# A change to a kernel

A Trainium2 kernel in raw Bass. Each change is traced through the code before it is run; then its result is given, and at the end why.

## The inputs

From the reference program:

~~~python
kernel_name = 'mk_vit_tower_d1_tok_img768_r4_ecd18a'
~~~

The reference program's inputs, by name, type and shape:

~~~text
x: float32 [2, 32, 128, 128]
L0_tok_conv_w: float32 [128, 32, 8, 8]
L0_tok_conv_b: float32 [128]
L0_tok_ln1_g: float32 [2, 128]
L0_tok_ln1_b: float32 [2, 128]
L0_tok_qkv_w: float32 [2, 128, 1536]
L0_tok_out_w: float32 [2, 512, 128]
L0_tok_out_b: float32 [2, 128]
L0_tok_ln2_g: float32 [2, 128]
L0_tok_ln2_b: float32 [2, 128]
L0_tok_ff1_w: float32 [2, 128, 512]
L0_tok_ff1_b: float32 [2, 512]
L0_tok_ff2_w: float32 [2, 512, 128]
L0_tok_ff2_b: float32 [2, 128]
L0_tok_lnf_g: float32 [128]
L0_tok_lnf_b: float32 [128]
L0_tok_head_w: float32 [128, 192]
L0_tok_head_b: float32 [192]
L0_attn_W_qkv: float32 [192, 576]
L0_attn_W_out: float32 [192, 192]
L0_attn_b_out: float32 [192]
L0_ffn_w_fc: float32 [768, 192]
L0_ffn_b_fc: float32 [768]
L0_ffn_w_proj: float32 [192, 768]
L0_ffn_b_proj: float32 [192]
L0_ffn_alpha_e: float32 [3]
L0_ffn_alpha_r: float32 [3]
~~~

## The kernel

This version passes the check below. Parts that the changes do not touch are left out, as marked.

~~~python
from contextlib import ExitStack
import numpy as np
import concourse.bass as bass
from concourse import mybir
F32 = mybir.dt.float32
F32R = mybir.dt.float32r
ALU = mybir.AluOpType
ACT = mybir.ActivationFunctionType
AX_X = mybir.AxisListType.X
P = 128
IMAGES, LAYERS = 2, 2
CHANNELS, SIDE, PATCH = 32, 128, 8
TOKENS = (SIDE // PATCH) ** 2
TILES = TOKENS // P
D = 128
KCONV = CHANNELS * PATCH * PATCH // P
# ... lines 17 to 21 left out
E = 192
EC = 96
ECH = E // EC
EA, EB = 128, 64
HG = 6
KVW = EC + HG
H3, D3 = 12, 16
HMAX = 768
HC = HMAX // P
EMBED, RATIO = (96, 144, 192), (2, 3, 4)
MIX = len(EMBED) * len(RATIO)
SEG = 48
HSEG, ESEG = HMAX // SEG, E // SEG
# ... lines 35 to 37 left out
for _name, _n in (("conv_b", 1), ("ln1_g", LAYERS), ("ln1_b", LAYERS), ("ln2_g", LAYERS), ("ln2_b", LAYERS),
                  ("ff1_b", LAYERS * FC), ("lnf_g", 1), ("lnf_b", 1), ("b_fc", HC)):
    COL[_name] = (sum(n for _, n in COL.values()), _n)
NCOL = sum(n for _, n in COL.values())
ROW, _at = {}, 0
for _name, _n in (("out_b", LAYERS * D), ("ff2_b", LAYERS * D), ("head_b", E), ("b_out", E), ("b_proj", E)):
    ROW[_name] = _at
# ... lines 45 to 54 stand in the diff
            return ctx.enter_context(nc.sbuf_tensor(name, shape, dt))
        def sem(name):
            return ctx.enter_context(nc.semaphore(name))
        def per_image(name, shape, dt=F32):
            return [sb(f"{name}{i}", shape, dt) for i in range(IMAGES)]
        def parts(name, shape):
            return sb(f"{name}_hi", shape, F32R), sb(f"{name}_lo", shape, F32R)
        small_sb = sb("small_sb", [P, P + KVW + NCOL])
        ident = small_sb[:, 0:P]
        headmask = small_sb[0:EC, P:P + KVW]
# ... lines 65 to 71 stand in the diff
        qkvw = [sb(f"qkvw{l}", [P, 3 * INNER]) for l in range(LAYERS)]
        qkw_parts = [parts(f"qkw{l}", [P, 2 * INNER]) for l in range(LAYERS)]
        ff1w_parts = [parts(f"ff1w{l}", [P, FF]) for l in range(LAYERS)]
        aqkvw = sb("aqkvw", [P, ECH, 3 * E])
        fcw = sb("fcw", [P, ECH, HMAX])
        aqkvw_parts = parts("aqkvw", [P, ECH, 3 * E])
        fcw_parts = parts("fcw", [P, ECH, HMAX])
        restw = [sb(f"restw{l}", [P, PAIRS * D + FF + FC * D]) for l in range(LAYERS)]
        rows_sb = sb("rows_sb", [P, NROW])
        mix_sb = sb("mix_sb", [MIX, HMAX + E + EB + HSEG + ESEG + 2])
# ... lines 82 to 87 left out
        ones = sb("ones", [P, E])
# ... lines 89 to 95 left out
        projb = sb("projb", [P, E])
# ... lines 97 to 104 left out
        def bias_row(name, n=0, width=D):
            at = ROW[name] + n * width
            return rows_sb[:, at:at + width]
# ... lines 108 to 111 left out
        stats = per_image("stats", [P, TILES, 9])
# ... lines 113 to 123 left out
        rksum = per_image("rksum", [P, PAIRS])
        nqmax = per_image("nqmax", [P, TILES, HEADS])
        qsum = per_image("qsum", [P, TILES, HEADS])
# ... lines 127 to 132 stand in the diff
        ykey = sb("ykey", [P, INNER])
        ctxbd = sb("ctxbd", [P, PAIRS, P])
        cw = sb("cw", [P, PAIRS, D])
        hid = sb("hid", [P, FC, TOKENS])
        spare = embed_sb[:].rearrange("p c n -> p (c n)")
# ... lines 138 to 145 left out
        hid3 = [patches1_sb[:, HC * i:HC * (i + 1), :] for i in range(IMAGES)]
# ... lines 147 to 150 left out
        qT3 = [patches1_sb[0:EC, IMAGES * HC + ECH * i:IMAGES * HC + ECH * (i + 1), :] for i in range(IMAGES)]
        attT3 = [qkvw[0][0:EC, i * ECH * TOKENS:(i + 1) * ECH * TOKENS].rearrange("p (c t) -> p c t", c=ECH)
                 for i in range(IMAGES)]
        outs_at = att_at + IMAGES * TILES * E
# ... lines 155 to 160 stand in the diff
        TURN1_BANK = [bank[4], bank[2], bank[3], bank[2]]
        TURN2_BANK = [bank[4], bank[6], bank[7], bank[4]]
        Q_BANK = [(bank[7], bank[1]), (bank[4], bank[3]), (bank[5], bank[1]), (bank[6], bank[2])]
        K_BANK = [(bank[5], bank[4]), (bank[6], bank[1]), (bank[3], bank[0]), (bank[3], bank[5])]
        KT_BANK = [(bank[2], bank[1]), (bank[0], bank[6]), (bank[4], bank[7]), (bank[5], bank[1])]
        QT_BANK = [(bank[5], bank[7]), (bank[0], bank[5]), (bank[3], bank[0]), (bank[7], bank[0])]
        ATT_BANK = [(bank[4], bank[3]), (bank[3], bank[7]), (bank[2], bank[2]), (bank[5], bank[2])]
        FF1_BANK = [(bank[4], bank[7]), (bank[0], bank[5]), (bank[4], bank[2]), (bank[5], bank[3])]
        FF2_BANK = [(bank[3], bank[0]), (bank[6], bank[4]), (bank[0], bank[7]), (bank[5], bank[4])]
        YK_BANK = [bank[4], bank[1], bank[4], bank[4]]
        CTX_BANK = [bank[7], bank[2], bank[0], bank[6]]
        CW_BANK = [bank[2], bank[6], bank[3], bank[3]]
# ... lines 173 to 176 left out
        TURN4_BANK = [bank[3], bank[5]]
        TURN4_REST_BANK = [bank[4], bank[1]]
        V3_BANK = [bank[3], bank[0]]
        CTX3_BANK = [bank[1], bank[6]]
        Q3_BANK = [bank[6], bank[3]]
        NUM3_BANK = [bank[1], bank[6]]
        AT3_BANK = [bank[5], bank[1]]
        ATT3_BANK = [bank[2], bank[7]]
        QK3_BANK = [(bank[5], bank[1]), (bank[3], bank[7])]
# ... lines 186 to 195 stand in the diff
            sem(n) for n in ("centred3", "centred_last", "coefficients_ready", "context3_done", "context3_ready", "context_block_ready_act",))
        context_block_ready_dve, context_done, context_out_done, context_scaled_ready, conv_done, denominator3_ready = (
            sem(n) for n in ("context_block_ready_dve", "context_done", "context_out_done", "context_scaled_ready", "conv_done", "denominator3_ready",))
        deviation1_ready, deviation2_ready, deviation3_ready, deviation4_ready, deviation_last_ready, fc3_done = (
            sem(n) for n in ("deviation1_ready", "deviation2_ready", "deviation3_ready", "deviation4_ready", "deviation_last_ready", "fc3_done",))
        ff1_done, ff1_weight_low, ff2_done, ff_in_high, ff_in_low, ff_in_ready = (
            sem(n) for n in ("ff1_done", "ff1_weight_low", "ff2_done", "ff_in_high", "ff_in_low", "ff_in_ready",))
        gelu3_ready, gelu_ready, h_and_proj_bias, h_mid, h_ready, head_done = (
            sem(n) for n in ("gelu3_ready", "gelu_ready", "h_and_proj_bias", "h_mid", "h_ready", "head_done",))
        head_in_ready, high3, high4, inverse3_ready, k_done, k_exp_ready = (
            sem(n) for n in ("head_in_ready", "high3", "high4", "inverse3_ready", "k_done", "k_exp_ready",))
        k_inverse_ready, k_max_ready, k_tokens_act, k_tokens_dve, k_turned, key_weight_high = (
            sem(n) for n in ("k_inverse_ready", "k_max_ready", "k_tokens_act", "k_tokens_dve", "k_turned", "key_weight_high",))
        key_weight_low0, keys_of_y_done, keys_of_y_ready_act, keys_of_y_ready_dve, last_turned, low3 = (
            sem(n) for n in ("key_weight_low0", "keys_of_y_done", "keys_of_y_ready_act", "keys_of_y_ready_dve", "last_turned", "low3",))
        low4, mean1_ready, mean2_ready, mean3_ready, mean4_ready, mean_last_ready = (
            sem(n) for n in ("low4", "mean1_ready", "mean2_ready", "mean3_ready", "mean4_ready", "mean_last_ready",))
        moments1_done, moments2_done, moments3_done, moments4_done, moments_done, moments_last_done = (
            sem(n) for n in ("moments1_done", "moments2_done", "moments3_done", "moments4_done", "moments_done", "moments_last_done",))
        normalised2, normalised4, numerators3_done, out3_done, out_ready, phi3_exp_ready = (
            sem(n) for n in ("normalised2", "normalised4", "numerators3_done", "out3_done", "out_ready", "phi3_exp_ready",))
        phi3_plus_one_ready, phi3_ready, proj3_done, proj_masks_ready, q3_columns, q3_turned = (
            sem(n) for n in ("phi3_plus_one_ready", "phi3_ready", "proj3_done", "proj_masks_ready", "q3_columns", "q3_turned",))
        q_columns_act, q_done, q_exp_ready, q_inverse_ready, q_max_ready, q_normalised = (
            sem(n) for n in ("q_columns_act", "q_done", "q_exp_ready", "q_inverse_ready", "q_max_ready", "q_normalised",))
        q_shifted, q_sum_ready, q_turned, qk3_done, query_weight_high, rest_high3 = (
            sem(n) for n in ("q_shifted", "q_sum_ready", "q_turned", "qk3_done", "query_weight_high", "rest_high3",))
        rest_high4, turned3, turned4, v3_done, v3_ready, x_and_ff2_bias = (
            sem(n) for n in ("rest_high4", "turned3", "turned4", "v3_done", "v3_ready", "x_and_ff2_bias",))
        x_mid, x_new, x_ready, xn_turned, y_high, y_low = (
# ... lines 226 to 231 stand in the diff
        @block.sync
        def _(sp):
            def load(dst, src, name):
                sp.dma_start(dst, src).then_inc(loaded[name], 16)
            def load_embed(n):
                at = slice(CONV_AT[n], CONV_AT[n + 1])
                sp.dma_start(embed_sb[:, at, :], embed0[:, at, :]).then_inc(loaded_embed[n], 16)
            def load_patches(n):
                at = slice(PATCH_AT[n], PATCH_AT[n + 1])
                sp.dma_start(patches1_sb[:, at, :], patches1[:, at, :]).then_inc(loaded_patches[n], 16)
# ... lines 242 to 260 stand in the diff
            load(restw[0][:], rest_w[0], "rest0")
            load(qkvw[1][:], qkv_w[1], "qkv1")
            load(restw[1][:], rest_w[1], "rest1")
            load(fcw[:], fc_w, "fc")
            load(projw[:], proj_w, "proj")
            load(aoutw[:], aout_w, "aout")
# ... lines 267 to 275 left out
        def _(pe):
            def warm_up(dst, n):
                for _ in range(n):
                    mm = nc.tensor.matmul(dst[:, 0:E], ones[:, 0:P], ones[:], start=True, stop=True)
                return mm
            def conv(i, first, last):
                for c in range(first, last):
                    for t in range(TILES):
# ... lines 284 to 295 stand in the diff
                return mm
            def turn3(dst, dst_rest, src):
                for t in range(TILES):
                    nc.tensor.transpose(dst[:, t * P:(t + 1) * P], src[:, t, 0:EA], ident)
                    mm = nc.tensor.transpose(dst_rest[0:EB, t * P:(t + 1) * P], src[:, t, EA:E], ident)
                return mm
            def q_high(s, t):
                l, i = divmod(s, IMAGES)
                for part in range(2):
                    mm = nc.tensor.matmul(Q_BANK[s][t][:], yT_hi[i][:, t * P:(t + 1) * P],
                                          qkw_parts[l][part][:, 0:INNER], start=(part == 0), stop=False)
                return mm
            def q_low(s, t):
                l, i = divmod(s, IMAGES)
                return nc.tensor.matmul(Q_BANK[s][t][:], yT_lo[i][:, t * P:(t + 1) * P],
                                        qkw_parts[l][0][:, 0:INNER], start=False, stop=True)
            def k_high(s, c):
                l, i = divmod(s, IMAGES)
                for part in range(2):
                    mm = nc.tensor.matmul(K_BANK[s][c // 2][:, (c % 2) * TOKENS:(c % 2 + 1) * TOKENS],
# ... lines 316 to 318 left out
            def k_low(s, c):
                l, i = divmod(s, IMAGES)
                return nc.tensor.matmul(K_BANK[s][c // 2][:, (c % 2) * TOKENS:(c % 2 + 1) * TOKENS],
                                        qkw_parts[l][0][:, INNER + c * P:INNER + (c + 1) * P], yT_lo[i][:],
                                        start=False, stop=True)
            def turn_k(s, t, half):
                for c in (2 * half, 2 * half + 1):
                    mm = nc.tensor.transpose(KT_BANK[s][t][:, c * P:(c + 1) * P], kexp[:, c, t * P:(t + 1) * P], ident)
                return mm
            def turn_q(s, t):
                for c in range(PAIRS):
                    mm = nc.tensor.transpose(QT_BANK[s][t][:, c * P:(c + 1) * P], qn[:, t, c * P:(c + 1) * P], ident)
# ... lines 331 to 334 left out
            def context(s, half):
                for p in (2 * half, 2 * half + 1):
                    at = 2 * INNER + p * P
                    mm = nc.tensor.matmul(CTX_BANK[s][:, p * P:(p + 1) * P], qkvw[s // IMAGES][:, at:at + P],
                                          ykey[:, p * P:(p + 1) * P], start=True, stop=True)
                return mm
            def context_out(s):
                for p in range(PAIRS):
                    mm = nc.tensor.matmul(CW_BANK[s][:, p * D:(p + 1) * D], ctxbd[:, p, :], outw(s // IMAGES, p),
                                          start=True, stop=True)
                return mm
            def attend(s, t, half):
                for c in (2 * half, 2 * half + 1):
                    mm = nc.tensor.matmul(ATT_BANK[s][t][:, 0:D], qT[:, t, c * P:(c + 1) * P], cw[:, c, :],
                                          start=(c == 0), stop=(c == PAIRS - 1))
                return mm
            def ff1_high(s, c):
                l, i = divmod(s, IMAGES)
                for part in range(2):
                    mm = nc.tensor.matmul(FF1_BANK[s][c // 2][:, (c % 2) * TOKENS:(c % 2 + 1) * TOKENS],
# ... lines 355 to 361 left out
            def ff2(s, c):
                for t in range(TILES):
                    mm = nc.tensor.matmul(FF2_BANK[s][t][:, 0:D], hid[:, c, t * P:(t + 1) * P],
# ... lines 365 to 371 left out
            def mix_proj_masks():
                for c in range(HC):
                    at = c * (ESEG + 1)
                    mm = nc.tensor.matmul(MIX_BANK[1][:, at:at + ESEG + 1], mask_h[:, c * P:(c + 1) * P],
# ... lines 376 to 379 left out
            def head(i, t):
                return nc.tensor.matmul(HEAD_BANK[i][:, t * E:(t + 1) * E], yT[i][:, t * P:(t + 1) * P], headw[:],
                                        start=True, stop=True)
            def rows192(dst, i, t, at, stages):
                tile = slice(t * P, (t + 1) * P)
                if "high" in stages:
                    nc.tensor.matmul(dst, yT3_hi[i][:, tile], aqkvw_parts[0][:, 0, at], start=True, stop=False)
                    mm = nc.tensor.matmul(dst, yT3_hi[i][:, tile], aqkvw_parts[1][:, 0, at], start=False, stop=False)
                if "low" in stages:
                    nc.tensor.matmul(dst, yT3_lo[i][:, tile], aqkvw_parts[0][:, 0, at], start=False, stop=False)
                    nc.tensor.matmul(dst, yT3_rest[i][:, tile], aqkvw_parts[0][:, 1, at], start=False, stop=False)
                    mm = nc.tensor.matmul(dst, yT3_rest[i][:, tile], aqkvw_parts[1][:, 1, at], start=False, stop=True)
# ... lines 392 to 398 left out
            def context3(i):
                for c in range(ECH):
                    for t in range(TILES):
                        mm = nc.tensor.matmul(CTX3_BANK[i][0:EC, c * KVW:(c + 1) * KVW],
# ... lines 403 to 405 left out
            def turn_heads(dst, src):
                for t in range(TILES):
                    for c in range(ECH):
                        at = c * TOKENS + t * P
                        mm = nc.tensor.transpose(dst[0:EC, at:at + P], src[:, t, c * EC:(c + 1) * EC], ident)
                return mm
            def numerators3(i):
                for t in range(TILES):
                    for c in range(ECH):
                        at = (t * ECH + c) * KVW
                        mm = nc.tensor.matmul(NUM3_BANK[i][:, at:at + KVW], qT3[i][:, c, t * P:(t + 1) * P],
                                              kv3[i][:, c, :], start=True, stop=True)
                return mm
            def attend3(i, t):
                for c in range(ECH):
                    mm = nc.tensor.matmul(ATT3_BANK[i][:, t * E:(t + 1) * E], attT3[i][:, c, t * P:(t + 1) * P],
# ... lines 422 to 432 left out
                return nc.tensor.matmul(PROJ3_BANK[i][t][:, 0:E], hid3[i][:, c, t * P:(t + 1) * P], projw[:, c, :],
                                        start=(c == 0), stop=(c == HC - 1))
            pe.wait_ge(consts_set, 1)
# ... lines 436 to 481 stand in the diff
            pe.wait_ge(q_normalised, 1)
            turn_q(0, 0).then_inc(q_turned, 1)
            pe.wait_ge(k_tokens_dve, 1)
# ... lines 485 to 487 left out
            pe.wait_ge(y_ready, 4)
# ... lines 489 to 493 left out
            pe.wait_ge(loaded["v0"], 16)
            context(0, 0).then_inc(context_done, 1)
            pe.wait_ge(y_low, 2)
            k_low(1, 0).then_inc(k_done, 1)
            k_high(1, 1)
            k_high(1, 2)
            k_low(1, 1).then_inc(k_done, 1)
            k_low(1, 2).then_inc(k_done, 1)
# ... lines 502 to 504 left out
            k_low(1, 3).then_inc(k_done, 1)
            q_high(1, 0)
            q_low(1, 0).then_inc(q_done, 1)
            q_high(1, 1)
            q_low(1, 1).then_inc(q_done, 1)
            pe.wait_ge(context_block_ready_act, 1)
            pe.wait_ge(context_block_ready_dve, 1)
            pe.wait_ge(loaded["rest0"], 16)
            context_out(0).then_inc(context_out_done, 1)
            pe.wait_ge(q_normalised, 2)
# ... lines 515 to 517 left out
            pe.wait_ge(k_exp_ready, 8)
# ... lines 519 to 836 left out
        def _(dve):
# ... lines 838 to 841 left out
            def mean_and_variance(i, t, of):
                return nc.vector.bn_aggr(mv[i][:, t, :], of[i][:, t, :])
# ... lines 844 to 867 left out
            def qk_low_part(l, half):
                at = slice(half * INNER, (half + 1) * INNER)
                return low_part(qkw_parts[l][1][:, at], qkvw[l][:, at], qkw_parts[l][0][:, at])
# ... lines 871 to 877 left out
            def q_max(s, t):
                return nc.vector.tensor_reduce(nqmax[s % IMAGES][:, t, :], by_head(Q_BANK[s][t][:]), AX_X, ALU.max,
                                               negate=True)
# ... lines 881 to 890 left out
            def evict(dst, src):
                return nc.vector.tensor_copy(dst, src)
# ... lines 893 to 948 left out
            nc.vector.memset(ones[:], 1.0).then_inc(consts_set, 1)
            nc.vector.memset(minus_half[:], -0.5).then_inc(consts_set, 1)
            for i in range(IMAGES):
                nc.vector.memset(stats[i][:, :, 6:8], 0.0).then_inc(consts_set, 1)
                nc.vector.memset(stats[i][:, :, 8:9], D * EPS_LN).then_inc(consts_set, 1)
# ... lines 954 to 957 left out
            nc.vector.memset(aqkvw_parts[1][EB:P, 1, :].bitcast(F32), 0.0).then_inc(consts_set, 1)
            nc.vector.memset(fcw_parts[1][EB:P, 1, :].bitcast(F32), 0.0).then_inc(consts_set, 1)
            dve.wait_ge(conv_done, 1)
            moments(0, 0, CONV_BANK[0][0][:, 0:D]).then_inc(moments_done, 1)
            dve.wait_ge(consts_set, 15)
            dve.wait_ge(moments_done, 1)
# ... lines 964 to 993 stand in the diff
            dve.wait_ge(consts_set, 1)
            dve.wait_ge(loaded["mix"], 16)
            mixing_coefficients().then_inc(coefficients_ready, 1)
            dve.wait_ge(q_max_ready, 2)
# ... lines 998 to 1001 left out
            q_inverse_sum(0, 0).then_inc(q_inverse_ready, 1)
            dve.wait_ge(conv_done, 3)
            moments(1, 0, CONV_BANK[1][0][:, 0:D]).then_inc(moments_done, 1)
            dve.wait_ge(k_turned, 2)
            evict(ktok[:, 0, :], KT_BANK[0][0][:]).then_inc(k_tokens_dve, 1)
            dve.wait_ge(moments_done, 3)
            mean_and_variance(1, 0, stats).then_inc(mean1_ready, 1)
            dve.wait_ge(mean1_ready, 3)
            dve.wait_ge(x_ready, 3)
            centre_and_gain(1, 0).then_inc(centred1, 1)
            dve.wait_ge(conv_done, 4)
            moments(1, 1, CONV_BANK[1][1][:, 0:D]).then_inc(moments_done, 1)
            widen_offset()
            dve.wait_ge(moments_done, 4)
            mean_and_variance(1, 1, stats).then_inc(mean1_ready, 1)
            dve.wait_ge(x_ready, 4)
            dve.wait_ge(mean1_ready, 4)
            centre_and_gain(1, 1).then_inc(centred1, 1)
            dve.wait_ge(deviation1_ready, 2)
            scale_and_offset(1, 0).then_inc(y_ready, 1)
            dve.wait_ge(centred1, 4)
            scale_and_offset(1, 1).then_inc(y_ready, 1)
# ... lines 1024 to 1058 left out
            q_inverse_sum(1, 1).then_inc(q_inverse_ready, 1)
            add_attention(0, 0).then_inc(x_mid, 1)
            dve.wait_ge(attention_done, 4)
            add_attention(0, 1).then_inc(x_mid, 1)
            dve.wait_ge(x_mid, 1)
            moments(0, 0, x[0][:, 0, :]).then_inc(moments2_done, 1)
            dve.wait_ge(x_mid, 2)
            moments(0, 1, x[0][:, 1, :]).then_inc(moments2_done, 1)
            dve.wait_ge(moments2_done, 1)
            mean_and_variance(0, 0, stats).then_inc(mean2_ready, 1)
            dve.wait_ge(moments2_done, 2)
            mean_and_variance(0, 1, stats).then_inc(mean2_ready, 1)
# ... lines 1071 to 1076 left out
            normalise(0, 0, x, D).then_inc(normalised2, 1)
            normalise(0, 1, x, D).then_inc(normalised2, 1)
# ... lines 1079 to 1081 left out
            add_attention(1, 0).then_inc(x_mid, 1)
            dve.wait_ge(x_mid, 3)
            moments(1, 0, x[1][:, 0, :]).then_inc(moments2_done, 1)
            dve.wait_ge(attention_done, 8)
            add_attention(1, 1).then_inc(x_mid, 1)
            dve.wait_ge(moments2_done, 3)
            mean_and_variance(1, 0, stats).then_inc(mean2_ready, 1)
            dve.wait_ge(x_mid, 4)
            moments(1, 1, x[1][:, 1, :]).then_inc(moments2_done, 1)
            dve.wait_ge(moments2_done, 4)
            mean_and_variance(1, 1, stats).then_inc(mean2_ready, 1)
            dve.wait_ge(deviation2_ready, 2)
            normalise(1, 0, x, D).then_inc(normalised2, 1)
            normalise(1, 1, x, D).then_inc(normalised2, 1)
# ... lines 1096 to 1101 stand in the diff
            moments(0, 0, x[0][:, 0, :]).then_inc(moments1_done, 1)
            dve.wait_ge(x_new, 2)
            moments(0, 1, x[0][:, 1, :]).then_inc(moments1_done, 1)
            dve.wait_ge(moments1_done, 1)
            mean_and_variance(0, 0, stats).then_inc(mean1_ready, 1)
            dve.wait_ge(moments1_done, 2)
            mean_and_variance(0, 1, stats).then_inc(mean1_ready, 1)
            dve.wait_ge(mean1_ready, 5)
            centre_and_gain(2, 0).then_inc(centred1, 1)
            dve.wait_ge(deviation1_ready, 3)
            dve.wait_ge(centred1, 5)
            scale_and_offset(2, 0).then_inc(y_ready, 1)
            centre_and_gain(2, 1).then_inc(centred1, 1)
            dve.wait_ge(centred1, 6)
            scale_and_offset(2, 1).then_inc(y_ready, 1)
# ... lines 1117 to 1122 stand in the diff
            moments(1, 0, x[1][:, 0, :]).then_inc(moments1_done, 1)
            dve.wait_ge(x_new, 4)
            moments(1, 1, x[1][:, 1, :]).then_inc(moments1_done, 1)
            dve.wait_ge(moments1_done, 3)
            mean_and_variance(1, 0, stats).then_inc(mean1_ready, 1)
            dve.wait_ge(moments1_done, 4)
            mean_and_variance(1, 1, stats).then_inc(mean1_ready, 1)
            dve.wait_ge(mean1_ready, 7)
            centre_and_gain(3, 0).then_inc(centred1, 1)
            dve.wait_ge(k_done, 10)
            k_max(2, 0).then_inc(k_max_ready, 1)
            dve.wait_ge(mean1_ready, 8)
            centre_and_gain(3, 1).then_inc(centred1, 1)
            dve.wait_ge(deviation1_ready, 4)
            dve.wait_ge(centred1, 7)
            scale_and_offset(3, 0).then_inc(y_ready, 1)
            dve.wait_ge(centred1, 8)
            scale_and_offset(3, 1).then_inc(y_ready, 1)
            dve.wait_ge(k_done, 12)
            k_max(2, 1).then_inc(k_max_ready, 1)
            q_max(2, 0).then_inc(q_max_ready, 1)
            dve.wait_ge(y_high, 4)
            low_part(yT_lo[1][:], TURN1_BANK[3][:, 0:TOKENS], yT_hi[1][:]).then_inc(y_low, 1)
            dve.wait_ge(q_max_ready, 5)
            q_shift(2, 0).then_inc(q_shifted, 1)
            dve.wait_ge(k_done, 14)
            k_max(3, 0).then_inc(k_max_ready, 1)
            q_max(2, 1).then_inc(q_max_ready, 1)
            dve.wait_ge(k_turned, 10)
            evict(ktok[:, 0, :], KT_BANK[2][0][:]).then_inc(k_tokens_dve, 1)
            dve.wait_ge(k_done, 16)
# ... lines 1154 to 1156 left out
            dve.wait_ge(q_max_ready, 6)
            q_shift(2, 1).then_inc(q_shifted, 1)
            dve.wait_ge(q_sum_ready, 5)
            q_inverse_sum(2, 0).then_inc(q_inverse_ready, 1)
# ... lines 1161 to 1380 left out
        def _(act):
            def evict(dst, src):
                return nc.scalar.activation(dst, src, ACT.Copy)
# ... lines 1384 to 1387 left out
            def k_exp(s, c):
                i = s % IMAGES
                return nc.scalar.activation(kexp[:, c, :], K_BANK[s][c // 2][:, (c % 2) * TOKENS:(c % 2 + 1) * TOKENS],
                                            ACT.Exp, bias=nkmax[i][:, c:c + 1], accum_out=ksum[i][:, c:c + 1])
# ... lines 1392 to 1411 left out
            def phi3_plus_one(i, t):
                return nc.scalar.activation(qk3p[i][:, t, :], QK3_BANK[i][t][:, 0:2 * E], ACT.Identity,
                                            bias=ones[:, 0:1], scale=rstd[i][:, t:t + 1])
            def v3_to_sbuf(i, t):
                return nc.scalar.activation(v3[i][:, t, :, 0:EC],
                                            V3_BANK[i][:, t * E:(t + 1) * E].rearrange("p (n e) -> p n e", e=EC),
                                            ACT.Copy, scale=rstd[i][:, t:t + 1])
# ... lines 1419 to 1424 stand in the diff
            evict(x[0][:, 1, :], CONV_BANK[0][1][:, 0:D]).then_inc(x_ready, 1)
            act.wait_ge(loaded["qkv0k"], 16)
            evict(qkw_parts[0][0][:, INNER:2 * INNER], qkvw[0][:, INNER:2 * INNER]).then_inc(key_weight_high, 1)
            act.wait_ge(loaded["qkv0q"], 16)
# ... lines 1429 to 1451 stand in the diff
            evict(yT_hi[1][:], TURN1_BANK[1][:, 0:TOKENS]).then_inc(y_high, 1)
            act.wait_ge(keys_of_y_ready_dve, 1)
            evict(ykey[:, 256:512], YK_BANK[0][:, 256:512]).then_inc(keys_of_y_ready_act, 1)
            act.wait_ge(loaded["qkv1"], 16)
            evict(qkw_parts[1][0][:, INNER:2 * INNER], qkvw[1][:, INNER:2 * INNER]).then_inc(key_weight_high, 1)
            evict(qkw_parts[1][0][:, 0:INNER], qkvw[1][:, 0:INNER]).then_inc(query_weight_high, 1)
            act.wait_ge(k_max_ready, 3)
            k_exp(1, 0).then_inc(k_exp_ready, 1)
            k_exp(1, 1).then_inc(k_exp_ready, 1)
# ... lines 1461 to 1465 left out
            k_exp(1, 2).then_inc(k_exp_ready, 1)
            k_exp(1, 3).then_inc(k_exp_ready, 1)
# ... lines 1468 to 1476 left out
            evict(ktok[:, 1, :], KT_BANK[1][1][:]).then_inc(k_tokens_act, 1)
# ... lines 1478 to 1482 left out
            act.wait_ge(loaded["rest1"], 16)
# ... lines 1484 to 1637 left out
        def _(pool):
# ... lines 1639 to 1642 left out
            def qk_low_part(l, half):
                at = slice(half * INNER, (half + 1) * INNER)
                return low_part(qkw_parts[l][1][:, at], qkvw[l][:, at], qkw_parts[l][0][:, at])
            def add_row(i, row):
                return nc.gpsimd.tensor_tensor(xb[i][:], x[i][:], row.unsqueeze(1).to_broadcast([P, TILES, D]),
                                               ALU.add)
            def add_row3(i, row):
                return nc.gpsimd.tensor_tensor(hb[i][:], h[i][:], row.unsqueeze(1).to_broadcast([P, TILES, E]),
                                               ALU.add)
            def normalise_q(s, t):
                return nc.gpsimd.tensor_tensor(
                    qn[:, t, :].rearrange("p (h d) -> p h d", h=HEADS), q[:, t, :].rearrange("p (h d) -> p h d", h=HEADS),
                    rqsum[s % IMAGES][:, t, :].unsqueeze(2).to_broadcast([P, HEADS, DH]), ALU.mult)
# ... lines 1656 to 1659 left out
            def mix_fc(c):
                view = fcw[:, c, :].rearrange("p (s n) -> p s n", n=SEG)
                return nc.gpsimd.tensor_tensor(view, view, fc_mix[:, c, :].unsqueeze(2).to_broadcast([P, HSEG, SEG]),
                                               ALU.mult)
            def mix_proj():
                for c in range(HC):
                    view = projw[:, c, :].rearrange("p (s n) -> p s n", n=SEG)
                    last = nc.gpsimd.tensor_tensor(view, view,
                                                   proj_mix[:, c, 0:ESEG].unsqueeze(2).to_broadcast([P, ESEG, SEG]),
                                                   ALU.mult)
                return last
# ... lines 1671 to 1683 stand in the diff
            pool.wait_ge(query_weight_high, 2)
            qk_low_part(1, 0)
            qk_low_part(1, 1)
            low_part(aqkvw_parts[1][:, 0, :], aqkvw[:, 0, :], aqkvw_parts[0][:, 0, :])
            pool.wait_ge(loaded["fc"], 16)
            mix_fc(0)
            add_row(1, bias_row("out_b", 0))
            pool.wait_ge(q_inverse_ready, 3)
            normalise_q(1, 0).then_inc(q_normalised, 1)
            pool.wait_ge(q_inverse_ready, 4)
# ... lines 1694 to 1713 stand in the diff
            pool.wait_ge(q_inverse_ready, 5)
            normalise_q(2, 0).then_inc(q_normalised, 1)
            add_row(0, bias_row("out_b", 1))
            pool.wait_ge(q_inverse_ready, 6)
            normalise_q(2, 1).then_inc(q_normalised, 1)
            low_part(ff1w_parts[1][1][:], ff1w(1), ff1w_parts[1][0][:]).then_inc(ff1_weight_low, 1)
            mix_biases()
            add_row(1, bias_row("out_b", 1))
            pool.wait_ge(q_inverse_ready, 7)
            normalise_q(3, 0).then_inc(q_normalised, 1)
            pool.wait_ge(q_inverse_ready, 8)
            normalise_q(3, 1).then_inc(q_normalised, 1)
# ... lines 1726 to 1729 left out
            add_row(0, bias_row("ff2_b", 1)).then_inc(x_and_ff2_bias, 1)
# ... lines 1731 to 1736 left out
            add_row(1, bias_row("ff2_b", 1)).then_inc(x_and_ff2_bias, 1)
# ... lines 1738 to 1740 left out
            add_row3(0, bias_row("b_out", 0, E))
            pool.wait_ge(mean_last_ready, 4)
            inverse_deviation(1).then_inc(deviation_last_ready, 1)
            pool.wait_ge(mean3_ready, 4)
            inverse_deviation(1).then_inc(deviation3_ready, 1)
            low_part(fcw_parts[1][:, 0, :], fcw[:, 0, :], fcw_parts[0][:, 0, :])
# ... lines 1747 to 1755 stand in the diff
def _rows192(w):
    return np.stack([w[0:EA], np.concatenate([w[EA:E], w[EA:E]])], axis=1)
def kernel(**inputs):
    import concourse.bacc as bacc
    from concourse.bass_utils import run_bass_kernel_spmd
    a = {k: np.asarray(v) for k, v in inputs.items()}
    T = "L0_tok_"
# ... lines 1763 to 1766 left out
    embed0 = _chunks(np.concatenate([convT, xt[0]], axis=1), P)
    patches1 = _chunks(xt[1], P)
    cols = [a[T + "conv_b"][None]]
    cols += [a[T + n] for n in ("ln1_g", "ln1_b", "ln2_g", "ln2_b")]
    cols += [a[T + "ff1_b"].reshape(LAYERS * FC, P), a[T + "lnf_g"][None], a[T + "lnf_b"][None],
             a["L0_ffn_b_fc"].reshape(HC, P)]
    headmask = np.zeros((P, KVW), np.float32)
    headmask[:EC, :EC] = np.kron(np.eye(HG, dtype=np.float32), np.ones((D3, D3), np.float32))
# ... lines 1775 to 1781 stand in the diff
                            _chunks(a[T + "ff2_w"][l], P).reshape(P, -1)], axis=1) for l in range(LAYERS)]
    mask_h = np.array([[u < r * e for u in range(HMAX)] for e in EMBED for r in RATIO], np.float32)
    mask_e = np.array([[u < e for u in range(E)] for e in EMBED for r in RATIO], np.float32)
# ... lines 1785 to 1791 stand in the diff
        "head_w": a[T + "head_w"], "aqkv_w": _rows192(a["L0_attn_W_qkv"]),
        "aout_w": _chunks(a["L0_attn_W_out"], EC),
    }
    host = {k: np.ascontiguousarray(v) for k, v in host.items()}
# ... lines 1796 to 1798 left out
    build(nc, out=out, **args)
# ... lines 1800 to 1802 left out
~~~

## The check

Each version is built for the chip and then run in the instruction-level simulator with its race detector on. The run must end, and the outputs must be finite and agree with the reference within bounds. A version can fail by a data race, a semaphore race, a deadlock, NaN or inf, wrong values, a read of memory that it has not written, or a refusal by the build. The simulator fills memory that was never written with NaN and refuses most reads of bytes that still belong to an earlier tile.

## Change 1, to the kernel above

~~~diff
--- before.py
+++ after.py
@@ -45,10 +45,9 @@
     _at += _n
 NROW = _at
 GROW = 2 * D
-CONV_AT = (0, 1, 2, 4, 6, 8, 10, 12, 14, 15, KCONV)
+CONV_AT = (0, 1, 4, 6, 8, 10, 12, 14, KCONV)
 PATCH_AT = (0, 4, 8, KCONV)
-CONV_PIECES = len(CONV_AT) - 1
-def build(nc, small, convb, norm_rows0, norm_rows1, embed0, patches1, qkv_w, rest_w, rows, mix, fc_w, proj_w,
+def build(nc, small, first_row, norm_rows1, embed0, patches1, qkv_w, rest_w, rows, mix, fc_w, proj_w,
           head_w, aqkv_w, aout_w, out):
     with ExitStack() as ctx:
         def sb(name, shape, dt=F32):
@@ -65,7 +64,6 @@
         def col(name, n=0):
             at = P + KVW + COL[name][0] + n
             return small_sb[:, at:at + 1]
-        convb_sb = sb("convb_sb", [1, D])
         norm_rows_sb = [sb(f"norm_rows_sb{l}", [P, GROW]) for l in range(LAYERS)]
         embed_sb = sb("embed_sb", [P, KCONV, D + TOKENS])
         patches1_sb = sb("patches1_sb", [P, KCONV, TOKENS])
@@ -127,6 +125,7 @@
         rqsum = per_image("rqsum", [P, TILES, HEADS])
         kexp = sb("kexp", [P, PAIRS, TOKENS])
         ktok = sb("ktok", [P, TILES, INNER])
+        first_row_sb = ktok[0:1, 0, 0:D + GROW]
         q = sb("q", [P, TILES, INNER])
         qn = sb("qn", [P, TILES, INNER])
         qT = sb("qT", [P, TILES, INNER])
@@ -155,6 +154,7 @@
         outs = [spare[:, outs_at + i * TILES * E:outs_at + (i + 1) * TILES * E].rearrange("p (t n) -> p t n", t=TILES)
                 for i in range(IMAGES)]
         bank = [ctx.enter_context(nc.psum_tensor(f"bank{i}", [P, 512], F32)) for i in range(8)]
+        FIRST_ROWS_BANK = bank[2]
         HROW_BANK = bank[6]
         CONV_BANK = [(bank[1], bank[5]), (bank[3], bank[6])]
         MIX_BANK = [bank[7], bank[0]]
@@ -186,10 +186,9 @@
         PROJ3_BANK = [(bank[0], bank[3]), (bank[4], bank[5])]
         FC3_BANK = [(bank[3], bank[2], bank[6]), (bank[5], bank[0], bank[0])]
         loaded = {n: sem(f"loaded_{n}") for n in (
-            "aout", "aqkv", "cb", "fc", "head", "mix", "proj", "qkv0k", "qkv0q", "qkv1", "rest0", "rest1",
-            "rg", "rows", "small", "v0")}
-        loaded_embed = [sem(f"loaded_embed{n}") for n in range(CONV_PIECES)]
-        loaded_patches = [sem(f"loaded_patches{n}") for n in range(len(PATCH_AT) - 1)]
+            "aout", "aqkv", "first_row", "fc", "head",
+            "mix", "proj", "qkv0k", "qkv0q", "qkv1", "rest0", "rest1",
+            "rows", "small", "v0")}
         aqkv_weight_high, attention3_columns, attention3_ready, attention3_turned, attention_done, centred1 = (
             sem(n) for n in ("aqkv_weight_high", "attention3_columns", "attention3_ready", "attention3_turned", "attention_done", "centred1",))
         centred3, centred_last, coefficients_ready, context3_done, context3_ready, context_block_ready_act = (
@@ -226,6 +225,10 @@
             sem(n) for n in ("x_mid", "x_new", "x_ready", "xn_turned", "y_high", "y_low",))
         y_ready, y_turned = (
             sem(n) for n in ("y_ready", "y_turned",))
+        loaded_embed = [sem(f"loaded_embed{n}") for n in range(len(CONV_AT) - 1)]
+        loaded_patches = [sem(f"loaded_patches{n}") for n in range(len(PATCH_AT) - 1)]
+        first_rows_done, first_rows_ready, query_weight_low0 = (
+            sem(n) for n in ("first_rows_done", "first_rows_ready", "query_weight_low0"))
         consts_set = sem("consts_set")
         stored = sem("stored")
         block = ctx.enter_context(nc.Block())
@@ -242,19 +245,18 @@
             def store(i, t):
                 sp.dma_start(out[i, :, t, :], outs[i][:, t, :]).then_inc(stored, 16)
             load_embed(0)
-            load(convb_sb[:], convb, "cb")
-            for n in range(1, CONV_PIECES):
+            load(first_row_sb, first_row, "first_row")
+            for n in range(1, len(CONV_AT) - 1):
                 load_embed(n)
+            load_patches(0)
             load(qkvw[0][:, INNER:2 * INNER], qkv_w[0][:, INNER:2 * INNER], "qkv0k")
-            load(norm_rows_sb[0][:], norm_rows0.to_broadcast([P, GROW]), "rg")
             load(small_sb[:], small, "small")
-            load_patches(0)
             load(qkvw[0][:, 0:INNER], qkv_w[0][:, 0:INNER], "qkv0q")
             load_patches(1)
-            load_patches(2)
+            load(mix_sb[:], mix, "mix")
             load(headw[:], head_w, "head")
             load(aqkvw[:], aqkv_w, "aqkv")
-            load(mix_sb[:], mix, "mix")
+            load_patches(2)
             load(norm_rows_sb[1][:], norm_rows1.to_broadcast([P, GROW]), "rows")
             load(rows_sb[:], rows.to_broadcast([P, NROW]), "rows")
             load(qkvw[0][:, 2 * INNER:], qkv_w[0][:, 2 * INNER:], "v0")
@@ -284,12 +286,21 @@
                         left = (embed_sb[:, c, D + t * P:D + (t + 1) * P] if i == 0
                                 else patches1_sb[:, c, t * P:(t + 1) * P])
                         mm = nc.tensor.matmul(CONV_BANK[i][t][:, 0:D], left, embed_sb[:, c, 0:D],
-                                              start=(c == 0), stop=(c == KCONV - 1))
-                        if c == KCONV - 1:
-                            mm.then_inc(conv_done, 1)
+                                              start=(c == 0), stop=False)
+                return mm
+            def conv_last(i, t):
+                c = KCONV - 1
+                left = (embed_sb[:, c, D + t * P:D + (t + 1) * P] if i == 0
+                        else patches1_sb[:, c, t * P:(t + 1) * P])
+                return nc.tensor.matmul(CONV_BANK[i][t][:, 0:D], left, embed_sb[:, c, 0:D], start=False, stop=True)
             def conv_bias(i):
                 for t in range(TILES):
-                    nc.tensor.matmul(CONV_BANK[i][t][:, 0:D], ones[0:1, 0:P], convb_sb[:], start=False, stop=False)
+                    mm = nc.tensor.matmul(CONV_BANK[i][t][:, 0:D], ones[0:1, 0:P], first_row_sb[:, 0:D],
+                                          start=False, stop=False)
+                return mm
+            def first_norm_rows():
+                return nc.tensor.matmul(FIRST_ROWS_BANK[:, 0:GROW], ones[0:1, 0:P], first_row_sb[:, D:D + GROW],
+                                        start=True, stop=True)
             def turn(dst, src):
                 for t in range(TILES):
                     mm = nc.tensor.transpose(dst[:, t * P:(t + 1) * P], src[:, t, 0:D], ident)
@@ -436,46 +447,66 @@
             warm_up(bank[0], 4)
             pe.wait_ge(loaded_embed[0], 16)
             conv(0, 0, 1)
-            pe.wait_ge(loaded["cb"], 16)
+            warm_up(bank[0], 2)
+            pe.wait_ge(loaded_embed[1], 16)
+            conv(0, 1, 4)
+            pe.wait_ge(loaded["first_row"], 16)
             conv_bias(0)
-            for n in range(1, CONV_PIECES):
-                pe.wait_ge(loaded_embed[n], 16)
-                conv(0, CONV_AT[n], CONV_AT[n + 1])
+            first_norm_rows().then_inc(first_rows_done, 1)
+            pe.wait_ge(loaded_embed[2], 16)
+            conv(0, 4, 6)
+            pe.wait_ge(loaded_embed[3], 16)
+            conv(0, 6, 8)
+            pe.wait_ge(loaded_embed[4], 16)
+            conv(0, 8, 10)
+            pe.wait_ge(loaded_embed[5], 16)
+            conv(0, 10, 12)
+            pe.wait_ge(loaded_embed[6], 16)
+            conv(0, 12, 14)
+            pe.wait_ge(loaded_embed[7], 16)
+            conv(0, 14, 15)
+            conv_last(0, 0).then_inc(conv_done, 1)
+            conv_last(0, 1).then_inc(conv_done, 1)
             pe.wait_ge(loaded_patches[0], 16)
-            conv(1, 0, 1)
+            conv(1, 0, 2)
             conv_bias(1)
-            conv(1, 1, 3)
+            conv(1, 2, 4)
             pe.wait_ge(y_ready, 2)
             pe.wait_ge(loaded["small"], 16)
             turn(TURN1_BANK[0], y[0]).then_inc(y_turned, 1)
-            conv(1, 3, 4)
             pe.wait_ge(y_high, 1)
             pe.wait_ge(key_weight_low0, 1)
             k_high(0, 0)
             pe.wait_ge(y_low, 1)
             k_low(0, 0).then_inc(k_done, 1)
             pe.wait_ge(consts_set, 15)
-            q_high(0, 0)
             k_high(0, 1)
-            q_low(0, 0).then_inc(q_done, 1)
+            k_low(0, 1).then_inc(k_done, 1)
+            pe.wait_ge(loaded_patches[1], 16)
+            conv(1, 4, 6)
             k_high(0, 2)
-            k_low(0, 1).then_inc(k_done, 1)
-            q_high(0, 1)
-            q_low(0, 1).then_inc(q_done, 1)
             k_low(0, 2).then_inc(k_done, 1)
             k_high(0, 3)
             k_low(0, 3).then_inc(k_done, 1)
-            pe.wait_ge(loaded_patches[1], 16)
-            conv(1, 4, 8)
+            pe.wait_ge(query_weight_low0, 1)
+            q_high(0, 0)
+            q_low(0, 0).then_inc(q_done, 1)
+            q_high(0, 1)
+            q_low(0, 1).then_inc(q_done, 1)
+            conv(1, 6, 8)
+            pe.wait_ge(loaded_patches[2], 16)
+            conv(1, 8, 10)
+            conv(1, 10, 12)
             pe.wait_ge(k_exp_ready, 2)
             turn_k(0, 0, 0).then_inc(k_turned, 1)
-            pe.wait_ge(loaded_patches[2], 16)
-            conv(1, 8, 12)
+            conv(1, 12, 14)
+            conv(1, 14, 15)
+            conv_last(1, 0).then_inc(conv_done, 1)
             pe.wait_ge(k_exp_ready, 4)
             turn_k(0, 0, 1).then_inc(k_turned, 1)
-            conv(1, 12, KCONV)
             pe.wait_ge(coefficients_ready, 1)
             mix_fc_masks()
+            conv_last(1, 1).then_inc(conv_done, 1)
             pe.wait_ge(q_shifted, 2)
             turn_k(0, 1, 0).then_inc(k_turned, 1)
             turn_k(0, 1, 1).then_inc(k_turned, 1)
@@ -964,30 +995,30 @@
             mean_and_variance(0, 0, stats).then_inc(mean1_ready, 1)
             dve.wait_ge(conv_done, 2)
             moments(0, 1, CONV_BANK[0][1][:, 0:D]).then_inc(moments_done, 1)
+            dve.wait_ge(moments_done, 2)
+            mean_and_variance(0, 1, stats).then_inc(mean1_ready, 1)
             dve.wait_ge(mean1_ready, 1)
             dve.wait_ge(x_ready, 1)
-            dve.wait_ge(loaded["rg"], 16)
+            dve.wait_ge(first_rows_ready, 1)
             centre_and_gain(0, 0).then_inc(centred1, 1)
-            dve.wait_ge(moments_done, 2)
-            mean_and_variance(0, 1, stats).then_inc(mean1_ready, 1)
             dve.wait_ge(mean1_ready, 2)
             dve.wait_ge(x_ready, 2)
             centre_and_gain(0, 1).then_inc(centred1, 1)
-            dve.wait_ge(key_weight_high, 1)
-            qk_low_part(0, 1).then_inc(key_weight_low0, 1)
             dve.wait_ge(deviation1_ready, 1)
             scale_and_offset(0, 0).then_inc(y_ready, 1)
             dve.wait_ge(centred1, 2)
             scale_and_offset(0, 1).then_inc(y_ready, 1)
-            dve.wait_ge(query_weight_high, 1)
-            qk_low_part(0, 0)
+            dve.wait_ge(key_weight_high, 1)
+            qk_low_part(0, 1).then_inc(key_weight_low0, 1)
             dve.wait_ge(y_high, 1)
             low_part(yT_lo[0][:], TURN1_BANK[0][:, 0:TOKENS], yT_hi[0][:]).then_inc(y_low, 1)
             dve.wait_ge(k_done, 2)
             k_max(0, 0).then_inc(k_max_ready, 1)
-            q_max(0, 0).then_inc(q_max_ready, 1)
             dve.wait_ge(k_done, 4)
             k_max(0, 1).then_inc(k_max_ready, 1)
+            dve.wait_ge(q_done, 1)
+            q_max(0, 0).then_inc(q_max_ready, 1)
+            dve.wait_ge(q_done, 2)
             q_max(0, 1).then_inc(q_max_ready, 1)
             dve.wait_ge(q_max_ready, 1)
             q_shift(0, 0).then_inc(q_shifted, 1)
@@ -1096,6 +1127,7 @@
             dve.wait_ge(xn_turned, 2)
             affine_high_part(1).then_inc(ff_in_high, 1)
             dve.wait_ge(ff2_done, 4)
+            dve.wait_ge(x_and_ff2_bias, 1)
             add_ff(0, 0).then_inc(x_new, 1)
             add_ff(0, 1).then_inc(x_new, 1)
             dve.wait_ge(x_new, 1)
@@ -1117,6 +1149,7 @@
             dve.wait_ge(y_high, 3)
             low_part(yT_lo[0][:], TURN1_BANK[2][:, 0:TOKENS], yT_hi[0][:]).then_inc(y_low, 1)
             dve.wait_ge(ff2_done, 8)
+            dve.wait_ge(x_and_ff2_bias, 2)
             add_ff(1, 0).then_inc(x_new, 1)
             add_ff(1, 1).then_inc(x_new, 1)
             dve.wait_ge(x_new, 3)
@@ -1419,6 +1452,8 @@
             def gelu3(i, c):
                 src = FC3_BANK[i][c // 2][:, (c % 2) * TOKENS:(c % 2 + 1) * TOKENS]
                 return nc.scalar.activation(hid3[i][:, c, :], src, ACT.Gelu_apprx_tanh, bias=fcb[:, c:c + 1])
+            act.wait_ge(first_rows_done, 1)
+            evict(norm_rows_sb[0][:], FIRST_ROWS_BANK[:, 0:GROW]).then_inc(first_rows_ready, 1)
             act.wait_ge(moments_done, 1)
             evict(x[0][:, 0, :], CONV_BANK[0][0][:, 0:D]).then_inc(x_ready, 1)
             act.wait_ge(moments_done, 2)
@@ -1429,23 +1464,23 @@
             evict(qkw_parts[0][0][:, 0:INNER], qkvw[0][:, 0:INNER]).then_inc(query_weight_high, 1)
             act.wait_ge(y_turned, 1)
             evict(yT_hi[0][:], TURN1_BANK[0][:, 0:TOKENS]).then_inc(y_high, 1)
-            act.wait_ge(loaded["aqkv"], 16)
-            evict(aqkvw_parts[0][:, 1, :], aqkvw[:, 1, :]).then_inc(aqkv_weight_high, 1)
             act.wait_ge(k_max_ready, 1)
             k_exp(0, 0).then_inc(k_exp_ready, 1)
-            evict(aqkvw_parts[0][:, 0, :], aqkvw[:, 0, :]).then_inc(aqkv_weight_high, 1)
             k_exp(0, 1).then_inc(k_exp_ready, 1)
             act.wait_ge(k_max_ready, 2)
             k_exp(0, 2).then_inc(k_exp_ready, 1)
+            k_exp(0, 3).then_inc(k_exp_ready, 1)
             act.wait_ge(q_shifted, 1)
             q_exp(0, 0).then_inc(q_exp_ready, 1)
-            k_exp(0, 3).then_inc(k_exp_ready, 1)
+            act.wait_ge(loaded["aqkv"], 16)
+            evict(aqkvw_parts[0][:, 1, :], aqkvw[:, 1, :]).then_inc(aqkv_weight_high, 1)
             act.wait_ge(moments_done, 3)
             evict(x[1][:, 0, :], CONV_BANK[1][0][:, 0:D]).then_inc(x_ready, 1)
             q_exp(0, 1).then_inc(q_exp_ready, 1)
             act.wait_ge(k_turned, 4)
             evict(ktok[:, 1, :], KT_BANK[0][1][:]).then_inc(k_tokens_act, 1)
             copy_fc_masks()
+            evict(aqkvw_parts[0][:, 0, :], aqkvw[:, 0, :]).then_inc(aqkv_weight_high, 1)
             act.wait_ge(moments_done, 4)
             evict(x[1][:, 1, :], CONV_BANK[1][1][:, 0:D]).then_inc(x_ready, 1)
             act.wait_ge(y_turned, 2)
@@ -1671,13 +1706,16 @@
             pool.wait_ge(consts_set, 15)
             pool.wait_ge(mean1_ready, 2)
             inverse_deviation(0).then_inc(deviation1_ready, 1)
+            pool.wait_ge(query_weight_high, 1)
+            qk_low_part(0, 0).then_inc(query_weight_low0, 1)
+            pool.wait_ge(q_inverse_ready, 1)
+            normalise_q(0, 0).then_inc(q_normalised, 1)
             pool.wait_ge(aqkv_weight_high, 1)
             low_part(aqkvw_parts[1][0:EB, 1, :], aqkvw[0:EB, 1, :], aqkvw_parts[0][0:EB, 1, :])
-            pool.wait_ge(q_inverse_ready, 1)
-            normalise_q(0, 0).then_inc(q_normalised, 1)
             pool.wait_ge(mean1_ready, 4)
             inverse_deviation(1).then_inc(deviation1_ready, 1)
             pool.wait_ge(loaded["rows"], 32)
+            pool.wait_ge(y_ready, 4)
             add_row(0, bias_row("out_b", 0))
             pool.wait_ge(q_inverse_ready, 2)
             normalise_q(0, 1).then_inc(q_normalised, 1)
@@ -1694,20 +1732,22 @@
             normalise_q(1, 1).then_inc(q_normalised, 1)
             pool.wait_ge(mean2_ready, 2)
             inverse_deviation(0).then_inc(deviation2_ready, 1)
-            add_row(0, bias_row("ff2_b", 0)).then_inc(x_and_ff2_bias, 1)
+            pool.wait_ge(normalised2, 2)
             low_part(ff1w_parts[0][1][:], ff1w(0), ff1w_parts[0][0][:]).then_inc(ff1_weight_low, 1)
             pool.wait_ge(ff_in_ready, 1)
             low_part(yT_lo[0][:], yT[0][:], yT_hi[0][:]).then_inc(ff_in_low, 1)
-            pool.wait_ge(x_mid, 4)
-            add_row(1, bias_row("ff2_b", 0)).then_inc(x_and_ff2_bias, 1)
+            add_row(0, bias_row("ff2_b", 0)).then_inc(x_and_ff2_bias, 1)
             pool.wait_ge(mean2_ready, 4)
             inverse_deviation(1).then_inc(deviation2_ready, 1)
+            pool.wait_ge(normalised2, 4)
+            add_row(1, bias_row("ff2_b", 0)).then_inc(x_and_ff2_bias, 1)
             pool.wait_ge(ff_in_ready, 2)
             low_part(yT_lo[1][:], yT[1][:], yT_hi[1][:]).then_inc(ff_in_low, 1)
             pool.wait_ge(mean1_ready, 6)
             inverse_deviation(0).then_inc(deviation1_ready, 1)
             pool.wait_ge(mean1_ready, 8)
             inverse_deviation(1).then_inc(deviation1_ready, 1)
+            pool.wait_ge(y_ready, 8)
             mix_fc(1)
             pool.wait_ge(loaded["proj"], 16)
             mix_proj()
@@ -1747,9 +1787,11 @@
             add_row3(1, bias_row("b_out", 0, E))
             pool.wait_ge(mean4_ready, 2)
             inverse_deviation(0).then_inc(deviation4_ready, 1)
+            pool.wait_ge(normalised4, 2)
+            add_row3(0, projb[:]).then_inc(h_and_proj_bias, 1)
             pool.wait_ge(mean4_ready, 4)
             inverse_deviation(1).then_inc(deviation4_ready, 1)
-            add_row3(0, projb[:]).then_inc(h_and_proj_bias, 1)
+            pool.wait_ge(normalised4, 4)
             add_row3(1, projb[:]).then_inc(h_and_proj_bias, 1)
 def _chunks(w, rows):
     return np.ascontiguousarray(w.reshape(w.shape[0] // rows, rows, w.shape[1]).transpose(1, 0, 2))
@@ -1775,7 +1817,7 @@
     headmask[:EC, EC:] = np.kron(np.eye(HG, dtype=np.float32), np.ones((D3, 1), np.float32))
     small = np.concatenate([np.eye(P, dtype=np.float32), headmask, np.concatenate(cols).T], axis=1)
     norm_rows = [np.concatenate([a[T + "ln1_g"][l], a[T + "ln1_b"][l]])[None] for l in range(LAYERS)]
-    convb = a[T + "conv_b"][None]
+    first_row = np.concatenate([a[T + "conv_b"][None], norm_rows[0]], axis=1)
     rows = np.concatenate([a[T + "out_b"].reshape(-1), a[T + "ff2_b"].reshape(-1), a[T + "head_b"],
                            a["L0_attn_b_out"], a["L0_ffn_b_proj"]])[None]
     rest = [np.concatenate([_chunks(a[T + "out_w"][l], P).reshape(P, -1), a[T + "ff1_w"][l],
@@ -1785,7 +1827,7 @@
     alpha_e = np.repeat(a["L0_ffn_alpha_e"], len(RATIO))[:, None]
     alpha_r = np.tile(a["L0_ffn_alpha_r"], len(EMBED))[:, None]
     host = {
-        "small": small, "convb": convb, "norm_rows0": norm_rows[0], "norm_rows1": norm_rows[1], "embed0": embed0, "patches1": patches1,
+        "small": small, "first_row": first_row, "norm_rows1": norm_rows[1], "embed0": embed0, "patches1": patches1,
         "qkv_w": a[T + "qkv_w"], "rest_w": np.stack(rest), "rows": rows,
         "mix": np.concatenate([mask_h, mask_e, mask_e[:, EA:], mask_h[:, ::SEG], mask_e[:, ::SEG], alpha_e, alpha_r], axis=1),
         "fc_w": _rows192(a["L0_ffn_w_fc"].T), "proj_w": _chunks(a["L0_ffn_w_proj"].T, P),
~~~

### Trace

1. Hunks in order.
 - `CONV_AT` becomes eight pieces; `convb` and `norm_rows0` merge into `first_row`; `convb_sb` is removed.
 - `first_row_sb = ktok[0:1, 0, 0:D + GROW]` is an alias; `FIRST_ROWS_BANK = bank[2]`.
 - Semaphores: `cb` and `rg` go. `first_row`, `first_rows_done`, `first_rows_ready` and `query_weight_low0` come.
 - SP: load order changes.
 - PE: `conv`/`conv_last` are split, `first_norm_rows` is added, K/Q/conv(1) are reordered.
 - DVE: `mean_and_variance(0, 1)` moves ahead of `centre_and_gain(0, 0)`. The key low part moves after the scales, the query low part leaves, `q_done` waits are added, and `x_and_ff2_bias` waits come before `add_ff`.
 - ACT: first rows are evicted, and aqkv evictions move later.
 - Pool: the query low part is added. `y_ready`, `normalised2` and `normalised4` waits are added; `add_row` and `add_row3` move.
 - Host: `first_row` is built.

2. Convolution coverage. KCONV = 32*64/128 = 16. The pieces are 0-1, 1-4, 4-6, 6-8, 8-10, 10-12, 12-14, 14-16, and `loaded_embed` has indices 0 to 7. PE runs c = 0, 1..3, 4..5, ..., 12..13, 14, then `conv_last` at 15. Image 1 runs 0-1, 2-3, 4-5, 6-7, 8-9, 10-11, 12-13, 14, 15 behind patches 0 (0-4), 1 (4-8) and 2 (8-16). Each chunk occurs once after its load. `start=(c == 0)` comes before `conv_bias` in both images. `conv_done` reaches 1, 2, 3, 4 in tile order.

3. Is the alias safe? `first_row` is [1, 128+256] = [1, 384], inside the 512 columns of `ktok[:, 0, :]`. The DMA fills it and PE waits `loaded["first_row"]`. Its last reader is `conv_bias(1)`. The first overwrite is `evict(ktok[:, 0, :], ...)` after `dve.wait_ge(k_turned, 2)`. The Trainium skill's TensorE page says matmuls complete in program order, and both `turn_k(0, 0, ...)` calls come after `conv_bias(1)`. Closed.

4. Bank 2. `first_norm_rows` writes 256 columns, one group with start and stop; operands are fp32 with one contraction row. ACT reads after `first_rows_done`. The next writer is `turn_k(0, 0, 0)` in `KT_BANK[0][0]`, after `k_exp_ready` 2. That needs `k_max_ready` 1, which DVE gives after `first_rows_ready`. The ACT read has therefore finished. `warm_up(bank[0], 2)` meets no other visible early user of bank 0.

5. Banks 1, 5, 4, 7. K writes bank 5 and Q writes bank 1 after `y_ready` 2, hence after `x_ready` 2, so the convolution results have been read. Bank 4 holds TURN1 until `y_low` 1; `k_high(0, 2)` comes later. `turn_k(0, 1, ...)` in bank 1 waits `q_shifted` 2. `mix_fc_masks`, if in bank 7, waits `coefficients_ready`, which DVE gives after `q_shift(0, 0)`. `conv(1, ...)` stays in banks 3 and 6. No overlap is found.

6. Q weights. Pool waits `query_weight_high` 1, writes `qkw_parts[0][1][:, 0:INNER]` and increments `query_weight_low0`; PE waits for it before `q_high(0, 0)`. DVE now waits `q_done` 1 and 2 before its two `q_max` calls, which replaces the order the old K counts implied. Closed.

7. DVE norm head, new order: `moments(0, 1)`; wait `moments_done` 2; `mean_and_variance(0, 1)` raises `mean1_ready` to 2; wait `mean1_ready` 1, `x_ready` 1, `first_rows_ready` 1; `centre_and_gain(0, 0)` raises `centred1` to 1; wait `mean1_ready` 2, `x_ready` 2; `centre_and_gain(0, 1)`; wait `deviation1_ready` 1; `scale_and_offset(0, 0)`. The scale consumes the centred tile: its siblings, `scale_and_offset(1, 0)` apart, are preceded by `dve.wait_ge(centred1, 2)`, `4`, `5`, `6`, `7`, `8`. What makes `centre_and_gain(0, 0)` complete before `scale_and_offset(0, 0)`?

8. Candidates in turn.
 - `mean1_ready` 2: its instruction is now issued before `centre_and_gain(0, 0)`, so it says nothing of it. Formerly it was issued after, and a wait on its completion also covered the centre in the in-order engine.
 - `x_ready` 2: ACT waits `moments_done` 2, earlier than the centre.
 - `deviation1_ready` 1: Pool waits `consts_set` 15 and `mean1_ready` 2, both earlier than the centre.
 - `centred1` 1: not waited; `dve.wait_ge(centred1, 2)` stands after `scale_and_offset(0, 0)`.

 No wait remains between the write and the read.

9. Does the intervening `centre_and_gain(0, 1)` supply the order? The skill's VectorE page says a same-engine read-after-write is not made safe by the DRAIN. It does report that one intervening op removed the stale read in measurement. That is an observation on silicon, not an ordering edge for a detector. The kernel waits even with an op between: `moments(0, 1, ...)` stands between `moments(0, 0, ...)` and its wait on `moments1_done` 1, and `scale_and_offset(0, 0)` precedes `wait_ge(centred1, 2)`. Image 1 lacks a direct `centred1` 3 wait, but `mean1_ready` 4 is incremented by an op issued after `centre_and_gain(1, 0)` and is waited, so it is covered. Tile (0, 0) alone lost its cover.

10. Deadlock check. ACT's first wait needs only the `first_row` load, the first two `load_embed` pieces, DVE's memset of `ones` and PE. `q_shifted` 1 needs Q, which needs Pool's low part, which needs `mean1_ready` 2 and ACT's query eviction; none waits on ACT's later lines. Pool's `y_ready` 4 needs `deviation1_ready` 2, given just before. `conv_last(1, 1)` waits `coefficients_ready`, issued by DVE before its wait on `conv_done` 4. ACT waits `k_turned` 4 after `q_exp(0, 1)`; PE needs `q_shifted` 2, and the `q_shift(0, 1)` line is left out. No cycle shows.

11. Tail. `add_ff` now waits `x_and_ff2_bias` 1 and 2. Pool's `add_row(0, bias_row("ff2_b", 0))` follows `normalised2` 2, and image 1 follows `normalised2` 4; both come after `x_mid`. `add_row3` with `projb` follows `normalised4`. The counts agree. The host concatenation gives conv_b, gain, offset, which matches the columns 0:D and D:D+GROW.

12. Weighing: the values would likely come out right on a sequential engine, and the aliases and banks close. The one open item is the read-after-write on image 0, tile 0 between `centre_and_gain(0, 0)` and `scale_and_offset(0, 0)`, whose former cover through `mean1_ready` 2 was lost by the reorder. It exists on every schedule. The forecast is a data race on the DVE; the residual doubt is whether the detector accepts the intervening op and whether the unseen helper bodies touch the same tile.

Verdict before the run: it fails with a data race (chance of passing: 21 in 100).

### Result

The version failed with a data race.

~~~text
RaceCondition: Single-core race (core 0)
READ(xg0) without proper synchronization with prior op WRITE(xg0) which is DVE instruction #20, but this READ is only synchronized with DVE instructions through #19.
Prior Instruction I-854 : DVE TensorScalarPtr wait:S[first_rows_ready]>=1 out=[dt.float32@xg0_set:[[256, 128], [1, 128]]] in=[dt.float32@x0_set:[[256, 128], [1, 128]], dt.float32@mv0_set:[[4, 128], [1, 1]], dt.float32@norm_rows_sb0_set:[[256, 128], [1, 128]]] op0=AluOpType.subtract reverse0=False op1=AluOpType.mult reverse1=False apply_transpose=False is_tensor_scalar_addr=False is_scalar_tensor_tensor=True is_tensor_tensor_scan=False negate_second_output=False  update:S[centred1]++1
Current Instruction I-859 : DVE TensorScalarPtr wait:S[deviation1_ready]>=1 out=[dt.float32@y0_set:[[256, 128], [1, 128]]] in=[dt.float32@xg0_set:[[256, 128], [1, 128]], dt.float32@rstd0_set:[[2, 128], [1, 1]], dt.float32@norm_rows_sb0_set+128:[[256, 128], [1, 128]]] op0=AluOpType.mult reverse0=False op1=AluOpType.add reverse1=False apply_transpose=False is_tensor_scalar_addr=False is_scalar_tensor_tensor=True is_tensor_tensor_scan=False negate_second_output=False  update:S[y_ready]++1
~~~

## Trying a fix

Step 8 found this fault: I-854, DVE #20, is `centre_and_gain(0, 0)` writing `xg0`, and I-859 is `scale_and_offset(0, 0)` reading it. Synchronization ends at #19, just before that write. The cure is the absent wait on `centred1` 1.

~~~diff
--- before.py
+++ after.py
@@ -1006,4 +1006,5 @@
             centre_and_gain(0, 1).then_inc(centred1, 1)
             dve.wait_ge(deviation1_ready, 1)
+            dve.wait_ge(centred1, 1)
             scale_and_offset(0, 0).then_inc(y_ready, 1)
             dve.wait_ge(centred1, 2)
~~~

The wait makes the write's own increment precede the read, and `centre_and_gain(0, 0)` is issued earlier, so it cannot deadlock. The later increment by `centre_and_gain(0, 1)` follows the counted one in the same queue, as at the `mean1_ready` 5 wait. Image 1 keeps its cover through `mean1_ready` 4, and the later tiles have direct waits. The remaining risk is a later race that this early stop hid, in the moved Pool or ACT work. Chance of passing: 83 in 100.

The patched version passed the check.

The run confirms that the added `centred1` 1 wait closes the reported race in the simulator and that the check finds no second fault behind it; the patched version was not run on a chip. The patch cures the fault: it orders the `xg0` read after its own writer and keeps every line of the change. The printed lines show no other place to mend.

## Why change 1 failed

The deciding rule: for the checker, a DVE read of what an earlier DVE instruction wrote needs an observed completion of that writer or of a DVE compute instruction issued after it, or an explicit drain between the two. The VectorE page agrees that the DRAIN does not make a read-after-write safe. Before the change, `dve.wait_ge(mean1_ready, 2)` observed a DVE instruction issued after the centre, and so covered it.

On a chip `centre_and_gain(0, 1)` stands between writer and reader, and the page reports that one intervening DVE op removed the stale read. By that measurement only the checker objects; this kernel on a chip is not run.

The trace in hindsight. The forecast was right, by the right cause. Steps 7 and 8 decided it, and they hold. Step 9 correctly separated the measured effect of an intervening op from an ordering edge; the result settles that the detector does not accept that op. The message also settles the doubt about helper bodies: both touch `xg0`. Step 10 rested partly on the left-out `q_shift(0, 1)` line, and step 5 said "if in bank 7" of `mix_fc_masks`, whose body is left out. The pass of the patched version settles, for the simulator, the alias, bank and deadlock doubts.

To carry over. When an instruction is moved ahead of another on the same engine, check whether a wait on its semaphore was also the only thing that proved the other one complete for a later access, on that engine or on another.
